# A change to a kernel

A Trainium2 kernel in raw Bass. Each change is traced through the code before it is run; then its result is given, and at the end why.

## The inputs

The reference program's inputs, by name, type and shape:

~~~text
L0_attn_x: float32 [4, 512, 128]
L0_attn_W_qkv: float32 [4, 128, 3072]
L0_attn_W_r: float32 [4, 128, 1024]
L0_attn_W_o: float32 [4, 1024, 128]
L0_attn_u: float32 [16, 64]
L0_attn_v: float32 [16, 64]
L0_attn_ln1_g: float32 [4, 128]
L0_attn_ln1_b: float32 [4, 128]
L0_attn_W_ff1: float32 [4, 128, 512]
L0_attn_b_ff1: float32 [4, 512]
L0_attn_W_ff2: float32 [4, 512, 128]
L0_attn_b_ff2: float32 [4, 128]
L0_attn_ln2_g: float32 [4, 128]
L0_attn_ln2_b: float32 [4, 128]
L0_ffn_gate_wi: float32 [128, 512]
L0_ffn_gate_bi: float32 [512]
L0_ffn_gate_wo: float32 [512, 128]
L0_ffn_gate_bo: float32 [128]
L0_ffn_exp_wi: float32 [8, 128, 512]
L0_ffn_exp_bi: float32 [8, 512]
L0_ffn_exp_wo: float32 [8, 512, 128]
L0_ffn_exp_bo: float32 [8, 128]
L0_c: float32 [4, 128]
L0_wmod: float32 [128, 768]
~~~

## The kernel

This version passes the check below. Parts that the changes do not touch are left out, as marked.

~~~python
import collections
from contextlib import ExitStack
import numpy as np
import concourse.bass as bass
from concourse import mybir
# ... lines 6 to 11 stand in the diff
P = 128
EPS = 1e-5
SELU_SCALE = 1.0507009873554805
SELU_ALPHA = 1.6732632423543772
def wait_alone(engine, signal, value):
    engine.wait_ge(signal, value)
    engine.nop(nofuse=True)
def places(fills, first_bank):
    on, found = [0, 0], {}
    for n, key in enumerate(fills):
        bank = (n + first_bank) % 2
        on[bank] += 1
# ... lines 24 to 30 stand in the diff
    DH = 64
# ... lines 32 to 38 stand in the diff
    QS = DH ** -0.5
    HEADS = 2 * PAIRS
    STEPS = PAIRS * KT
    LAST = PAIRS - 1
    QR = 32
# ... lines 44 to 55 left out
    FIRST, FIRST_ON = places([("kr", i) for i in range(L * PAIRS)] + [("c", 0), ("k", 0), ("q", 0), ("v", 0)], 0)
    BODY, BODY_ON = places([key for keys in FILLS_AT for key in keys], len(FIRST) % 2)
    END, END_ON = places([("h1", 0)] + [("f1", f) for f in range(FT)] + [("f2", 0), ("f2", 1)], 0)
    FILLS = len(BODY)
    ITEMS = L * B
# ... lines 61 to 67 stand in the diff
    with ctx:
        def sb(name, shape, dt=F32):
            return ctx.enter_context(nc.sbuf_tensor(name, shape, dt))
        def ps(name, banks=1):
            return ctx.enter_context(nc.psum_tensor(name, [P, banks * 512], F32))
        def sem(name):
            return ctx.enter_context(nc.semaphore(name))
        X = sb("X", [P, NT * D])
        H = sb("H", [P, (B + 1) * KT * D])
        HTC = sb("HTC", [P, S])
        MOD = sb("MOD", [P, B, 3 * D])
        CT = sb("CT", [P, B])
        CE = sb("CE", [P, B])
# ... lines 81 to 91 stand in the diff
        QL = sb("QL", [P, 2, S], F32R)
        KH = sb("KH", [P, 2, S], F32R)
        KL = sb("KL", [P, 2, S], F32R)
        KR = sb("KR", [P, 2, S])
        KS = sb("KS", [P, S])
        QF = sb("QF", [P, S])
        ONE = sb("ONE", [P, P], F32R)
        CRP = sb("CRP", [P, 2, S], F32R)
        WC = sb("WC", [P, L, HEADS])
        VV = sb("VV", [P, 4, KT, P])
        PR = sb("PR", [P, 4, 2, S])
        TR = sb("TR", [P, 2, KT, 2 * KT, KT, QR])
        PT = sb("PT", [P, 2, KT, 2, KT, P])
        VEC = sb("VEC", [P, 2, S])
        F = sb("F", [P, FT, S])
        Y = sb("Y", [P, KT, D])
        Z = sb("Z", [P, KT, D])
        YT = sb("YT", [P, S])
        ST = sb("ST", [P, NT, 6])
        MV = sb("MV", [P, NT, 2])
        VE = sb("VE", [P, NT])
        RS = sb("RS", [P, NT])
        HALF = sb("HALF", [P, NT])
        MIN = sb("MIN", [P, 4, 2])
        SUM = sb("SUM", [P, 4, 2])
        RC = sb("RC", [P, 4, 2])
        tr0 = TR[:, 0].rearrange("p a b c d -> p (a b c d)")
        tr1 = TR[:, 1].rearrange("p a b c d -> p (a b c d)")
        pt0 = PT[:, 0].rearrange("p a b c d -> p (a b c d)")
        pr = PR[:, :, :, :].rearrange("p a b c -> p (a b c)")
        WR = tr0.rearrange("p (l n) -> p l n", l=L)
        RT = tr1[:, 0:S]
        KRS = PT[:, :].rearrange("p s i h k n -> p (s i h k n)").rearrange("p (l a n) -> p l a n", l=2, a=PAIRS)
        UV = pr[:, 0:2 * HD].rearrange("p (a b) -> p a b", a=2)
# ... lines 126 to 153 stand in the diff
        FB = [SB[i // 2][:, i % 2 * 512:i % 2 * 512 + 512] for i in range(4)]
        ld_x, ld_c, ld_k, ld_moe, ld_ewo = (sem(n) for n in ("ld_x", "ld_c", "ld_k", "ld_moe", "ld_ewo"))
        ld_w = [sem(f"w{i}") for i in range(3)]
        ld_r = sem("ld_r")
        ld_kr = [sem(f"kr{i}") for i in range(2)]
        ld_o, ld_wo, ld_rt, ld_h = (sem(n) for n in ("ld_o", "ld_wo", "ld_rt", "ld_h"))
        ld_t = [sem(f"t{i}") for i in range(2)]
        ident_ok = sem("ident_ok")
        dve_ok = sem("dve_ok")
        var_ok, rstd_ok = sem("var_ok"), sem("rstd_ok")
        exp_c, cb_ok, mod_ok, mod_in = sem("exp_c"), sem("cb_ok"), sem("mod_ok"), sem("mod_in")
        norm_ok, tr_ok, tr_in = sem("norm_ok"), sem("tr_ok"), sem("tr_in")
        wc_ok, htc_ok, zero_ok = sem("wc_ok"), sem("htc_ok"), sem("zero_ok")
        ks_ok, kh_ok, k_ok, ql_ok = (sem(n) for n in ("ks_ok", "kh_ok", "k_ok", "ql_ok"))
        th_ok, c_out = sem("th_ok"), sem("c_out")
        kr_out = [sem(f"kr_out{i}") for i in range(2)]
        terms_d = nc.dram_tensor("key_terms", [L, PAIRS, 4, S], F32).ap()
        kr_d = nc.dram_tensor("keys_of_positions", [L, P, PAIRS, S], F32).ap()
        fill_ok = sem("fill_ok")
        bank_in = [sem(f"bank{i}_in") for i in range(2)]
        score_ok, min_ok, exp_ok, rec_ok, prob_ok = (sem(n) for n in ("score_ok", "min_ok", "exp_ok", "rec_ok", "prob_ok"))
        turn_ok = sem("turn_ok")
        mv_in = [[sem(f"mv{i}{half}_in") for half in "ab"] for i in range(2)]
# ... lines 177 to 184 stand in the diff
            return it * (FILLS // 2) + (FIRST_ON[k] + 1)
        def item_before(it):
            return ((it + (B - 1)) & (B - 1)) + (it < 1)
        def on_act_probs(n):
            return n % KT == 2
# ... lines 190 to 195 left out
        def _(sp):
            xt = x_d.rearrange("b (t p) d -> p (b t) d", p=P)
            ot = out_d.rearrange("b (t p) d -> p b t d", p=P)
            sp.dma_start(CT[:, :], c_d).then_inc(ld_c, 16)
            sp.dma_start(WM[:, :], wmod_d).then_inc(ld_c, 16)
            sp.dma_start(X[:, :].rearrange("p (t d) -> p t d", d=D), xt).then_inc(ld_x, 16)
# ... lines 202 to 259 left out
            def load_item(l, it, nl, before={}, after={}):
                steps = sp.snap(it * STEPS)
                pairs = sp.snap(it * PAIRS)
                for p in range(PAIRS):
                    if p in before:
                        before[p]()
                    if p == 5:
                        wait_alone(sp, fill_ok, fills_before(it) + BODY["h1", 0][0])
                        wait_alone(sp, h2_ok, it + 1)
                        sp.dma_start(Y[:, :, :].rearrange("p a b -> p (a b)"), H[:, bass.ts(sp.snap((it + 1) & (B - 1)), S)]).then_inc(ld_h, 16)
                    wait_alone(sp, turn_ok, steps + (p * KT + 2))
                    wait_alone(sp, pv_ok, pairs + (p + 1))
                    move(p - 1)
                    wait_alone(sp, score_ok, steps * 2 + (p + 1) * KT * 2)
# ... lines 274 to 290 stand in the diff
                next_o(l, it)
                with sp.Fori(1, B - 1) as b:
                    load_item(l, sp.snap(l * B + b), l)
                it = sp.snap(l * B + (B - 1))
                nl = sp.snap((l + 1) & (L - 1))
                load_item(l, it, nl, after={1: lambda: next_w(nl, it, 0), 4: lambda: next_w(nl, it, 1)})
                next_w(nl, it, 2)
            sp.wait_ge(turn_ok, ITEMS * STEPS + 2)
            sp.wait_ge(pv_ok, ITEMS * PAIRS + 1)
            move(LAST)
            sp.wait_ge(ld_kr[0], 16 * (2 + ITEMS * PAIRS // 2))
            sp.wait_ge(ld_kr[1], 16 * (1 + ITEMS * PAIRS // 2))
            for i in range(2):
# ... lines 304 to 319 stand in the diff
            pool.wait_ge(ident_ok, 1)
            nc.gpsimd.affine_select(out=ident[:, :], in_=ident[:, :], compare_op=ALU.not_equal, fill=1.0, base=0,
# ... lines 322 to 327 stand in the diff
            def rstd(n, tiles):
                pool.wait_ge(var_ok, n)
                nc.gpsimd.tensor_tensor(RS[:, 0:tiles], VE[:, 0:tiles], HALF[:, 0:tiles], ALU.pow).then_inc(rstd_ok, 1)
            def sum_k(p, pairs, loads, table, on_bank):
                _, k, m = table["k", p]
                wait_alone(pool, ld_kr[p % 2], loads + (p // 2 + 1) * 16)
                wait_alone(pool, bank_in[k], on_bank[k] + m)
                nc.gpsimd.tensor_tensor(KS[:, :], KS[:, :], KR[:, p % 2, :], ALU.add).then_inc(ks_ok, 1)
# ... lines 336 to 338 left out
            def low_k(p, pairs):
                wait_alone(pool, kh_ok, pairs + (p + 1))
                nc.gpsimd.tensor_tensor(KL[:, p % 2, :], KS[:, :], KH[:, p % 2, :].bitcast(F32), ALU.subtract).then_inc(k_ok, 1)
            def low_q(p, table, on_bank):
                _, k, m = table["q", p]
                wait_alone(pool, bank_in[k], on_bank[k] + m)
                nc.gpsimd.tensor_tensor(QL[:, p % 2, :], QF[:, :], QH[:, p % 2, :].bitcast(F32), ALU.subtract).then_inc(ql_ok, 1)
            def probs(n, steps):
                wait_alone(pool, rec_ok, steps + (n + 2))
                for h in range(2):
                    pr = PR[:, n % 4, h, :]
                    last = nc.gpsimd.tensor_scalar(pr, pr, RC[:, n % 4, h:h + 1], 1.0, ALU.mult, ALU.mult)
# ... lines 351 to 395 left out
                            affine(i, it, slot, params)
            probs(STEPS - 1, (ITEMS - 1) * STEPS)
            rstd(2 * L * B + 2, KT)
            for i in range(2):
                affine(i, ITEMS, B - 1, (L + 1) * (16 * LOADS_O))
# ... lines 401 to 407 stand in the diff
            nc.scalar.activation(CE[:, :], CT[:, :], ACT.Exp, scale=-1.0).then_inc(exp_c, 1)
            def take_fill(key, table, fills, pairs):
                kind, p = key
                n, k, _ = table[key]
                bank = PJ[k]
                act.wait_ge(fill_ok, fills + n)
                if kind == "k":
                    if table is BODY:
                        wait_alone(act, k_ok, pairs + p)
                    nc.scalar.mul(KS[:, :], bank[:, :], -QS).then_inc(bank_in[k], 1)
                elif kind == "q":
# ... lines 419 to 422 left out
                    nc.scalar.activation(QF[:, :], bank[:, :], ACT.Identity, bias=U[:, c:c + 1]).then_inc(bank_in[k], 1)
# ... lines 424 to 448 left out
            with act.Fori(0, ITEMS) as it:
# ... lines 450 to 452 left out
                for n in range(STEPS):
# ... lines 454 to 458 left out
                    for h in range(2):
                        nc.scalar.activation(PR[:, n % 4, h, :], SB[n % 2][:, h * 512:h * 512 + 512], ACT.Exp,
                                             bias=MIN[:, n % 4, h:h + 1], scale=-1.0, accum_out=SUM[:, n % 4, h:h + 1]
# ... lines 462 to 465 left out
                    if on_act_probs(n - 1):
                        act.wait_ge(rec_ok, steps + (n + 1))
                        for h in range(2):
                            pr = PR[:, (n - 1) % 4, h, :]
                            ins = nc.scalar.mul(pr, pr, RC[:, (n - 1) % 4, h:h + 1])
                        ins.then_inc(act_ok, 1)
            for p in range(PAIRS, PAIRS + 3):
                take_vec(p - 3, (ITEMS - 1) * PAIRS)
# ... lines 474 to 489 stand in the diff
            def norm_stats(src, tiles, link, n):
                for t in range(tiles):
                    last = v.bn_stats(ST[:, t, :], src[:, t * D:(t + 1) * D])
                link(last)
                for t in range(tiles):
                    last = v.bn_aggr(MV[:, t, :], ST[:, t, :])
                link(last)
                v.tensor_scalar(VE[:, 0:tiles], MV[:, 0:tiles, 1], EPS, None, ALU.add).then_inc(var_ok, 1)
                wait_alone(dve, rstd_ok, n)
            def normalise(dst, src, tiles, link):
                for t in range(tiles):
                    last = v.tensor_scalar(dst[:, t * D:(t + 1) * D], src[:, t * D:(t + 1) * D], MV[:, t, 0:1],
                                           RS[:, t:t + 1], ALU.subtract, ALU.mult)
                link(last)
            def row(ap):
                return ap.unsqueeze(1).to_broadcast([P, KT, D])
            def tk(ap):
                return ap.rearrange("p (t d) -> p t d", d=D)
            def chain(base):
                n = [0]
                def link(ins):
                    n[0] += 1
                    ins.then_inc(dve_ok, 1)
                    if isinstance(base, int):
                        dve.wait_ge(dve_ok, base + n[0])
                    else:
                        wait_alone(dve, dve_ok, base + n[0])
                return link, n
# ... lines 518 to 585 left out
            LINKS = 4
# ... lines 587 to 635 left out
            _, k, _ = FIRST["c", 0]
# ... lines 637 to 640 left out
            with dve.Fori(0, ITEMS) as it:
# ... lines 642 to 647 left out
                links = dve.snap(it * LINKS + before)
# ... lines 649 to 658 left out
                assert n1[0] == LINKS, n1
            reciprocals(STEPS - 1, (ITEMS - 1) * STEPS)
            for n in range(STEPS - 2, STEPS):
                turn(n, (ITEMS - 1) * (STEPS - PAIRS), (ITEMS - 1) * PAIRS, (ITEMS - 1) * (PAIRS // 2 * MOVED))
# ... lines 663 to 669 stand in the diff
            end = (ITEMS + 1) * LINKS + before + B - 1
            def bank_total(table, key):
                return on_bank_before(table[key][1], ITEMS) + table[key][2]
            for n in (0, 1, 2, 3, 4, 7, 5, 6, 8):
                finish(n, ITEMS, B - 1, link, END, fills_before(ITEMS))
# ... lines 675 to 758 stand in the diff
            def mod_rows(n):
                for b in range(B):
                    i = n * B + b
                    if i >= 2:
                        pe.wait_ge(mod_in, i - 1)
                    mm(PJ[b % 2][:, 0:3 * D], CB[:, b, :], WM[:, n * 3 * D:(n + 1) * 3 * D], start=True, stop=True
                       ).then_inc(mod_ok, 1)
            def transposes(bank, src):
                for t in range(KT):
                    last = nc.tensor.transpose(bank[:, t * P:(t + 1) * P], src[:, t * P:(t + 1) * P], ident[:, :])
# ... lines 769 to 772 left out
            def part(key, table, fills, on_bank):
                kind, p = key
                n, k, m = table[key]
                bank = PJ[k]
                pe.wait_ge(bank_in[k], on_bank[k] + (m - 1))
                if kind in ("q", "k"):
                    c = (0 if kind == "q" else HD) + p % PAIRS * P
                    ins = mm(bank[:, :], WQKV[:, c:c + P], HTC[:, :], start=True, stop=True)
                elif kind == "v":
                    c = 2 * HD + p % PAIRS * P
                    for q in range(KT):
                        ins = mm(bank[:, q * P:(q + 1) * P], HTC[:, q * P:(q + 1) * P], WQKV[:, c:c + P],
                                 start=True, stop=True)
                elif kind == "kr":
                    l, p = divmod(p, PAIRS)
                    ins = mm(bank[:, :], WR[:, l, p * P:(p + 1) * P], RT[:, :], start=True, stop=True)
# ... lines 789 to 898 left out
            pe.wait_ge(ld_o, (L + 1) * 16 * LOADS_O)
            for key in END:
                if key[0] == "h1":
                    pe.wait_ge(h1_ok, ITEMS + 1)
                if key == ("f1", 0):
                    _, j, c = END["h1", 0]
                    pe.wait_ge(bank_in[j], on_bank[j] + c)
                part(key, END, fills_before(ITEMS), on_bank)
            for k in range(2):
                pe.wait_ge(bank_in[k], on_bank_before(k, ITEMS) + END_ON[k])
            mod_rows(1)
            for b in range(B):
                pe.wait_ge(norm_ok, B + b + 1)
                if b >= 2:
# ... lines 913 to 945 stand in the diff
    a = {k: np.asarray(x) for k, x in inputs.items()}
    B, S, D = a["L0_attn_x"].shape
    L = a["L0_attn_W_qkv"].shape[0]
    FT = a["L0_attn_b_ff1"].shape[1] // P
    E = a["L0_ffn_exp_bi"].shape[0]
# ... lines 951 to 953 left out
    enc = np.concatenate([np.sin(ang), np.cos(ang)], axis=-1).astype(np.float32)
    g = lambda n: a["L0_" + n]
    arrays = [
        g("attn_x"), g("attn_W_qkv"), g("attn_W_r"), g("attn_W_o"),
        g("attn_u").reshape(-1, P).T, np.stack([g("attn_u").reshape(-1), g("attn_v").reshape(-1)]),
# ... lines 959 to 965 stand in the diff
    sent, args = {}, []
    for i, x in enumerate(arrays):
        x = np.ascontiguousarray(x)
        sent[f"in_{i}"] = x
        args.append(nc.dram_tensor(f"in_{i}", x.shape, mybir.dt.from_np(x.dtype), kind="ExternalInput").ap())
# ... lines 971 to 974 left out
~~~

## The check

Each version is built for the chip and then run in the instruction-level simulator with its race detector on. The run must end, and the outputs must be finite and agree with the reference within bounds. A version can fail by a data race, a semaphore race, a deadlock, NaN or inf, wrong values, a read of memory that it has not written, or a refusal by the build. The simulator fills memory that was never written with NaN and refuses most reads of bytes that still belong to an earlier tile. The race detector takes semaphore waits and drains, with what follows from them, as order. Queue order serves between TensorE's matmuls and transposes, except in the row-tile case below; on another engine it does not order a compute instruction's write after an earlier compute instruction's read, whatever the distance. It also counts as data races, when nothing orders them, two engines on one PSUM bank and 32-partition quadrant, reads included; two matmuls from different row tiles of one tiling mode into one bank and quadrant; and two Pool instructions in which different Q7 cores both read or both write the same 16 partitions, the cores being counted from each operand's start partition. A wait on an engine's compute instruction covers its earlier compute instructions. Most reads of SBUF or PSUM bytes last written under another tensor's name are refused, padding included.

## Change 1, to the kernel above

~~~diff
--- before.py
+++ after.py
@@ -6,6 +6,7 @@
 F32 = mybir.dt.float32
 F32R = mybir.dt.float32r
 U32 = mybir.dt.uint32
+I32 = mybir.dt.int32
 ALU = mybir.AluOpType
 ACT = mybir.ActivationFunctionType
 AX_X = mybir.AxisListType.X
@@ -24,7 +25,7 @@
         found[key] = (n + 1, bank, on[bank])
     return found, on
 def adaln_block(nc, x_d, wqkv_d, wr_d, wo_d, u_d, uv_d, ln1g_d, ln1b_d, wf1_d, bf1_d, wf2_d, bf2_d, ln2g_d, ln2b_d,
-                gwi_d, gbi_d, gwo_d, gbo_d, ewi_d, ebi_d, ewo_d, ebo_d, c_d, wmod_d, rt_d, out_d):
+                gwi_d, gbi_d, gwo_d, gbo_d, ew_d, ewo_d, c_d, wmod_d, rt_d, out_d):
     B, S, D = x_d.shape
     L, _, QKV = wqkv_d.shape
     HD = QKV // 3
@@ -32,7 +33,7 @@
     PAIRS = HD // P
     DF = wf1_d.shape[2]
     FT = DF // P
-    E = ewi_d.shape[0]
+    E, _, WW = ew_d.shape
     KT = S // P
     NT = B * KT
     STEPS = PAIRS * 2 * KT
@@ -61,7 +62,13 @@
     assert FILLS % 2 == 0 and len(FIRST) % 2 == 0 and PAIRS % 2 == 0
     assert B & (B - 1) == 0 and L & (L - 1) == 0 and FT == 4
     LOG_B = B.bit_length() - 1
-    UNITS = E + 1
+    GT = 2 * P
+    CAPACITY = NT * P
+    GROUPS = (2 * NT * P - E) // GT + E
+    RW = 2 * D + 4
+    NOWHERE = 2.0 ** 17
+    THRESHOLDS = CAPACITY // GT
+    CLEARED = (E * CAPACITY + 2 * GT) // ITEMS * RW // P
     LNP = 5
     LOADS_O = 8
     ctx = ExitStack()
@@ -81,11 +88,12 @@
         CB = sb("CB", [P, B, P])
         WM = sb("WM", [P, 6 * D])
         WQKV = sb("WQKV", [P, QKV])
-        WO = sb("WO", [P, PAIRS, D])
-        WF1 = sb("WF1", [P, DF])
-        WF2 = sb("WF2", [P, FT, D])
+        WP = sb("WP", [P, PAIRS * D + DF + FT * D + LNP * D])
+        WO = WP[:, 0:PAIRS * D].rearrange("p (a d) -> p a d", d=D)
+        WF1 = WP[:, PAIRS * D:PAIRS * D + DF]
+        WF2 = WP[:, PAIRS * D + DF:PAIRS * D + DF + FT * D].rearrange("p (a d) -> p a d", d=D)
+        LN = WP[:, PAIRS * D + DF + FT * D:].rearrange("p (n d) -> p n d", d=D)
         BF1 = sb("BF1", [P, FT])
-        LN = sb("LN", [P, LNP, D])
         U = sb("U", [P, PAIRS])
         ident = sb("ident", [P, P])
         QH = sb("QH", [P, 2, S], F32R)
@@ -126,28 +134,47 @@
         WRV = pr[:, 2 * HD:3 * HD]
         TERM_HIGH, TERM_LOW = (F[0:L * HEADS, n, :].bitcast(F32R) for n in range(2))
         EWO = tr0.rearrange("p (e f d) -> p e f d", e=E, f=FT)
-        EWI = pr.rearrange("p (e f) -> p e f", e=E)
+        WT = pr[:, 0:4 * WW].rearrange("p (s c) -> p s c", s=4)
         HID = PT[:, 1].rearrange("p a b c d -> p (a b c d)").rearrange("p (s f n) -> p s f n", s=2, f=FT)
         HT = pt0[:, 0:B * S]
         EX = pt0[:, B * S:B * S + FT * S].rearrange("p (f n) -> p f n", f=FT)
         RL = F
-        ACC = Z
+        ROW = [at[:, 0:2 * KT * RW].rearrange("p (t k c) -> p t k c", t=KT, k=2) for at in (WQKV, WP)]
+        GR = WQKV[:, 0:8 * RW].rearrange("p (s h c) -> p s h c", s=4, h=2)
+        HIDG = HID.rearrange("p s f n -> p s (f n)")[:, :, 0:FT * GT].rearrange("p s (f n) -> p s f n", f=FT)
+        XT = YT[:, :].rearrange("p (s n) -> p s n", s=2)
+        OUTR = Z[:, :, :].rearrange("p (s h) d -> p s h d", s=2)
         GWI = tr1[:, 0:DF]
         GWO = tr1[:, DF:DF + FT * D].rearrange("p (f d) -> p f d", f=FT)
         at = DF + FT * D
-        EBO = tr1[:, at:at + E * D].rearrange("p (e d) -> p e d", e=E)
-        at += E * D
         GBO = tr1[:, at:at + D]
         GBI = tr1[:, at + D:at + D + FT]
         at += D + FT
-        EBI = tr1[:, at:at + E * FT].rearrange("p (e f) -> p e f", e=E)
+        def small(*shape):
+            nonlocal at
+            n = int(np.prod(shape))
+            flat = tr1[:, at:at + n]
+            at += n
+            names = "abcd"[:len(shape)]
+            return flat.rearrange(f"p ({' '.join(names)}) -> p {' '.join(names)}", **dict(zip(names, shape)))
+        BEFORE, ONES = small(P), small(P)
+        HIT, SEEN, MARK = small(2, KT * 2, E), small(2, 2 * KT + 1, E), small(KT * 2, E)
+        RANK, SPOT, SPOTU = small(KT, E), small(KT * 2), small(B, KT * 2).bitcast(U32)
+        BASE, FIRST_BASE, COUNT, ENDS = small(E), small(E), small(E), small(E)
+        STEP, EDGE, UPTO, WORK = small(THRESHOLDS), small(E, THRESHOLDS), small(E, E), small(E, E)
+        NTH, PLACE = small(GROUPS), small(2)
+        PAST, PICK = small(GROUPS, E), small(GROUPS, E)
+        WHO, SINCE, LEFT, FROM = small(GROUPS), small(GROUPS), small(GROUPS), small(GROUPS)
+        REAL, SPARE = small(GROUPS, 2), small(GROUPS, 2)
+        KEEP, TRASH, DEST = (small(GROUPS, 2).bitcast(U32) for n in range(3))
+        TABLE = small(2, GROUPS).bitcast(I32)
+        assert at <= 8 * KT * P
         TOP = sb("TOP", [P, KT, 8])
         TIX = sb("TIX", [P, KT, 8], U32)
         TIF = sb("TIF", [P, KT, 8])
-        W12 = sb("W12", [P, KT, 2, E])
         WS = sb("WS", [P, KT, 2])
-        WG = sb("WG", [P, KT, E])
         IOTA = sb("IOTA", [P, E])
+        ZERO = sb("ZERO", [P, CLEARED // 5])
         SB = [ps(f"SB{i}", 2) for i in range(2)]
         PVB, OAC = ps("PVB"), ps("OAC")
         PJ = [ps(f"PJ{i}") for i in range(2)]
@@ -177,8 +204,15 @@
         act_ok = sem("act_ok")
         pv_ok, vec_in, o_ok, o_in = (sem(n) for n in ("pv_ok", "vec_in", "o_ok", "o_in"))
         yn_ok, ys_ok, h1_ok, zn_ok, zs_ok, h2_ok = (sem(n) for n in ("yn_ok", "ys_ok", "h1_ok", "zn_ok", "zs_ok", "h2_ok"))
-        e1_ok, ee_ok, er_ok, et_ok, eh_ok, e2_ok, ey_ok, fin_ok, st_out = (
-            sem(n) for n in ("e1_ok", "ee_ok", "er_ok", "et_ok", "eh_ok", "e2_ok", "ey_ok", "fin_ok", "st_out"))
+        e1_ok, ee_ok, er_ok, et_ok, eh_ok, e2_ok, ey_ok, st_out = (
+            sem(n) for n in ("e1_ok", "ee_ok", "er_ok", "et_ok", "eh_ok", "e2_ok", "ey_ok", "st_out"))
+        x_ok, const_ok, pj_in, seen_ok, rk_ok, rk_in, row_ok, mark_ok, spot_ok = (
+            sem(n) for n in ("x_ok", "const_ok", "pj_in", "seen_ok", "rk_ok", "rk_in", "row_ok", "mark_ok", "spot_ok"))
+        table_ok, xt_ok, sum_out, x_out, clear_out = (sem(n) for n in ("table_ok", "xt_ok", "sum_out", "x_out", "clear_out"))
+        rows_out = [sem(f"rows{i}_out") for i in range(2)]
+        ld_g = [sem(f"g{i}") for i in range(4)]
+        rows_d = nc.dram_tensor("expert_rows", [E * CAPACITY + 2 * GT, RW], F32).ap()
+        sums_d = nc.dram_tensor("sums", [NT * P + P, D], F32).ap()
         def fills_before(it):
             return it * FILLS + len(FIRST)
         def on_bank_before(k, it):
@@ -274,17 +308,25 @@
                     load_terms(l if p + 2 < PAIRS else nl, (p + 2) % PAIRS)
                     wait_alone(sp, ks_ok, pairs + (p + 2))
                     load_kr(l if p + 3 < PAIRS else nl, (p + 3) % PAIRS)
+                    if p == 5:
+                        clear(it)
                     if p in after:
                         after[p]()
             def next_w(l, it, i):
                 wait_alone(sp, fill_ok, fills_before(it) + (i and BODY["v", (4, LAST)[i - 1]][0]))
                 load_w(l, i)
+            def clear(it):
+                n = (E * CAPACITY + 2 * GT) // ITEMS
+                sp.dma_start(rows_d[bass.ds(sp.snap(it * n), n), :].rearrange("r c -> (r c)").rearrange("(p n) -> p n", p=P
+                                                                                                        ).rearrange("p (a n) -> p a n", a=5),
+                             ZERO[:, :].unsqueeze(1).to_broadcast([P, 5, CLEARED // 5])).then_inc(clear_out, 16)
             def next_wo(l, it):
                 wait_alone(sp, o_ok, it + 1)
                 load_wo(l)
             def next_o(l, it):
                 wait_alone(sp, h2_ok, it + 2)
                 load_o(l)
+            sp.wait_ge(ident_ok, 4)
             with sp.Fori(0, L) as l:
                 it = sp.snap(l * B)
                 load_item(l, it, l, {2: lambda: next_wo(l, it)})
@@ -304,16 +346,28 @@
                 sp.wait_ge(ld_t[i], 16 * (1 + ITEMS * PAIRS // 2))
             sp.wait_ge(o_ok, ITEMS + 1)
             for dst, src in ((GWI, gwi_d), (GWO, gwo_d.rearrange("(a p) d -> p a d", p=P)), (GBI, gbi_d),
-                             (EBI, ebi_d), (GBO, gbo_d.partition_broadcast(P)),
-                             (EBO, ebo_d.rearrange("e d -> (e d)").partition_broadcast(P).rearrange("p (e d) -> p e d", e=E))):
+                             (GBO, gbo_d.partition_broadcast(P))):
                 sp.dma_start(dst, src).then_inc(ld_moe, 16)
-            sp.dma_start(EWI, ewi_d.rearrange("e p f -> p e f")).then_inc(ld_ewo, 16)
             for e in range(E):
                 sp.dma_start(EWO[:, e], ewo_d[e].rearrange("(a p) d -> p a d", p=P)).then_inc(ld_ewo, 16)
-            for g in range(B):
-                sp.wait_ge(fin_ok, g + 1)
-                sp.dma_start(ot[:, g], X[:, g * S:(g + 1) * S].rearrange("p (t d) -> p t d", d=D)).then_inc(st_out, 16)
-            sp.wait_ge(st_out, 16 * B)
+            sp.wait_ge(clear_out, 16 * ITEMS)
+            sp.wait_ge(x_ok, B)
+            sp.dma_start(sums_d[NT * P:, :], ZERO[:, 0:D]).then_inc(x_out, 16)
+            sp.dma_start(sums_d[0:NT * P, :].rearrange("(t p) d -> p t d", p=P), X[:, :].rearrange("p (t d) -> p t d", d=D)
+                         ).then_inc(x_out, 16)
+            sp.wait_ge(table_ok, 1)
+            for i in range(2):
+                sp.wait_ge(rows_out[i], 16 * 2 * KT * (B // 2))
+            for i in range(GROUPS):
+                if i >= 4:
+                    sp.wait_ge(ey_ok, i - 3)
+                e = sp.value_load(TABLE[0:1, 0, i:i + 1], min_val=0, max_val=E - 1)
+                sp.dma_start(WT[:, i % 4, :], ew_d[bass.ds(e, 1)].rearrange("o p c -> p (o c)")).then_inc(ld_g[i % 4], 16)
+                at = sp.value_load(TABLE[0:1, 1, i:i + 1], min_val=0, max_val=E * CAPACITY)
+                sp.dma_start(GR[:, i % 4], rows_d[bass.ds(at, GT), :].rearrange("(h p) c -> p h c", p=P)).then_inc(ld_g[i % 4], 16)
+            sp.wait_ge(sum_out, 32 * GROUPS)
+            sp.dma_start(out_d.rearrange("b s d -> (b s) d"), sums_d[0:NT * P, :]).then_inc(st_out, 16)
+            sp.wait_ge(st_out, 16)
         @block.gpsimd
         def _(pool):
             nc.gpsimd.memset(ident[:, :], 0.0).then_inc(ident_ok, 1)
@@ -322,6 +376,7 @@
                                     pattern=[[-1, P]], channel_multiplier=1).then_inc(ident_ok, 1)
             nc.gpsimd.iota(IOTA[:, :], [[1, E]], base=0, channel_multiplier=0,
                            allow_small_or_imprecise_dtypes=True).then_inc(ident_ok, 1)
+            nc.gpsimd.memset(ZERO[:, :], 0.0)
             nc.gpsimd.memset(HALF[:, :], -0.5).then_inc(ident_ok, 1)
             nc.gpsimd.memset(tr1[:, S:], 0.0)
             pool.wait_ge(ident_ok, 4)
@@ -401,7 +456,51 @@
             rstd(2 * L * B + 3, KT)
             for i in range(2, 4):
                 affine(i, ITEMS, B - 1, (L + 1) * (16 * LOADS_O))
+            pool.wait_ge(o_ok, ITEMS + 1)
+            nc.gpsimd.memset(ONES, 1.0).then_inc(const_ok, 1)
+            pool.wait_ge(const_ok, 1)
+            nc.gpsimd.affine_select(out=BEFORE, in_=ONES, compare_op=ALU.is_gt, fill=0.0, base=0,
+                                    pattern=[[1, P]], channel_multiplier=-1).then_inc(const_ok, 1)
+            nc.gpsimd.iota(NTH, [[1, GROUPS]], base=0, channel_multiplier=0, allow_small_or_imprecise_dtypes=True)
+            nc.gpsimd.iota(PLACE, [[P, 2]], base=0, channel_multiplier=1, allow_small_or_imprecise_dtypes=True).then_inc(const_ok, 1)
             rstd(2 * L * B + 4, NT)
+            for i in range(3):
+                pool.wait_ge(ld_w[i], 16 * (L + 1))
+            def copies(b):
+                pool.wait_ge(norm_ok, B + b + 1)
+                if b >= 2:
+                    pool.wait_ge(rows_out[b % 2], 16 * 2 * KT)
+                h = H[:, b * S:(b + 1) * S].rearrange("p (t d) -> p t d", d=D)
+                nc.gpsimd.memset(ROW[b % 2][:, :, :, 2 * D + 1:], 0.0)
+                for k in range(2):
+                    nc.gpsimd.tensor_copy(ROW[b % 2][:, :, k, 0:D], h)
+                nc.gpsimd.iota(ROW[b % 2][:, :, :, 2 * D].bitcast(U32), [[P, KT], [0, 2]], base=b * S, channel_multiplier=1
+                               ).then_inc(mark_ok, 1)
+            for b in range(2):
+                copies(b)
+            for b in range(B):
+                pool.wait_ge(mark_ok, b + 1)
+                pool.wait_ge(row_ok, b + 1)
+                pool.wait_ge(spot_ok, b + 1)
+                for t in range(KT):
+                    for k in range(2):
+                        i = t * 2 + k
+                        pool.indirect_dma_start(
+                            out=rows_d, out_offset=bass.IndirectOffsetOnAxis(ap=SPOTU[:, b, i:i + 1], axis=0),
+                            in_=ROW[b % 2][:, t, k, :], in_offset=None, bounds_check=E * CAPACITY - 1, oob_is_err=False
+                        ).then_inc(rows_out[b % 2], 16)
+                if b + 2 < B:
+                    copies(b + 2)
+            pool.wait_ge(x_out, 32)
+            for i in range(GROUPS):
+                pool.wait_ge(ey_ok, i + 1)
+                if i >= 1:
+                    pool.wait_ge(sum_out, 32 * i)
+                for h in range(2):
+                    pool.indirect_dma_start(
+                        out=sums_d, out_offset=bass.IndirectOffsetOnAxis(ap=DEST[:, i, h:h + 1], axis=0),
+                        in_=OUTR[:, i % 2, h, :], in_offset=None, bounds_check=NT * P + P - 1, oob_is_err=True,
+                        compute_op=ALU.add).then_inc(sum_out, 16)
         @block.scalar
         def _(act):
             act.wait_ge(ld_c, 32)
@@ -474,16 +573,24 @@
             for key in END:
                 if on_act(key):
                     take_fill(key, END, fills_before(ITEMS), 0)
-            act.wait_ge(ld_moe, 16 * 6)
-            with act.Fori(0, B) as g:
-                tiles = act.snap(g * (UNITS * FT))
-                for j in range(UNITS * FT):
-                    u, f = divmod(j, FT)
-                    bias = GBI[:, f:f + 1] if u == 0 else EBI[:, u - 1, f:f + 1]
-                    act.wait_ge(e1_ok, tiles + (j + 1))
-                    act.wait_ge(eh_ok, tiles + (j + 1))
-                    nc.scalar.activation(EX[:, j % 4, :], FB[j % 4][:, :], ACT.Exp, bias=bias).then_inc(ee_ok, 1)
-                    nc.scalar.activation(RL[:, j % 4, :], FB[j % 4][:, :], ACT.Relu, bias=bias).then_inc(er_ok, 1)
+            act.wait_ge(ld_moe, 16 * 4)
+            for j in range(B * FT):
+                f = j % FT
+                act.wait_ge(e1_ok, j + 1)
+                act.wait_ge(eh_ok, j + 1)
+                nc.scalar.activation(EX[:, j % 4, :], FB[j % 4], ACT.Exp, bias=GBI[:, f:f + 1]).then_inc(ee_ok, 1)
+                nc.scalar.activation(RL[:, j % 4, :], FB[j % 4], ACT.Relu, bias=GBI[:, f:f + 1]).then_inc(er_ok, 1)
+            for i in range(GROUPS):
+                for half in range(2):
+                    j = B * FT + 2 * i + half
+                    act.wait_ge(e1_ok, j + 1)
+                    act.wait_ge(eh_ok, j + 1)
+                    for kind, out, signal in ((ACT.Exp, EX, ee_ok), (ACT.Relu, RL, er_ok)):
+                        for c in range(2):
+                            cols = slice(c * GT, (c + 1) * GT)
+                            ins = nc.scalar.activation(out[:, j % 4, cols], FB[j % 4][:, cols], kind,
+                                                       bias=WT[:, i % 4, DF + 2 * half + c:DF + 2 * half + c + 1])
+                        ins.then_inc(signal, 1)
         @block.vector
         def _(dve):
             v = nc.vector
@@ -663,7 +770,7 @@
             def add_branch(b):
                 x, branch = tk(X[:, b * S:(b + 1) * S]), tk(H[:, b * S:(b + 1) * S])
                 link(v.tensor_tensor(branch, branch, row(MOD[:, b, 2 * D:3 * D]), ALU.mult))
-                return v.tensor_tensor(x, x, branch, ALU.add)
+                v.tensor_tensor(x, x, branch, ALU.add).then_inc(x_ok, 1)
             link, n1 = chain(ITEMS * LINKS + before)
             for b in range(B - 1):
                 add_branch(b)
@@ -675,84 +782,148 @@
             wait_alone(dve, h2_ok, ITEMS + 2)
             link, n2 = chain(end)
             dve.wait_ge(dve_ok, end)
-            link(add_branch(B - 1))
+            add_branch(B - 1)
+            dve.wait_ge(x_ok, B)
             take_mod(1)
             modulated(2 * L * B + 4, link)
             take_transposed()
             dve.wait_ge(tr_in, B)
             signed_gate(link)
-            before2 = end + n2[0]
-            dve.wait_ge(ld_moe, 16 * 6)
+            dve.wait_ge(ld_moe, 16 * 4)
             dve.wait_ge(ident_ok, 4)
-            for signal, n in ((er_ok, 4), (eh_ok, 4), (ey_ok, 1)):
+            dve.wait_ge(const_ok, 3)
+            for signal, n in ((er_ok, 4), (eh_ok, 4)):
                 dve.sem_inc(signal, n)
-            TILES = UNITS * FT
-            y, acc = Y[:, :, :], ACC[:, :, :]
-            GLINKS = 8 + UNITS - 1
-            with dve.Fori(0, B) as g:
-                tiles = dve.snap(g * TILES)
-                links = dve.snap(g * GLINKS + before2)
-                link, n3 = chain(links)
-                def capped(j):
-                    dve.wait_ge(ee_ok, tiles + (j + 1))
-                    e = EX[:, j % 4, :]
-                    v.tensor_scalar(e, e, 1.0, -1.0, ALU.min, ALU.add).then_inc(et_ok, 1)
-                def selu(j):
-                    u, f = divmod(j, FT)
-                    if u >= 2 and f == 0:
-                        dve.wait_ge(e2_ok, g * UNITS + (u - 1))
-                    wait_alone(dve, et_ok, tiles + (j + 1))
-                    dve.wait_ge(er_ok, tiles + (j + 5))
-                    v.scalar_tensor_tensor(out=HID[:, u % 2, f, :], in0=EX[:, j % 4, :], scalar=SELU_ALPHA,
-                                           in1=RL[:, j % 4, :], op0=ALU.mult, op1=ALU.add).then_inc(eh_ok, 1)
-                def top2():
-                    for t in range(KT):
-                        last = v.max(TOP[:, t, :], Y[:, t, :])
-                    link(last)
-                    for t in range(KT):
-                        last = v.max_index(TIX[:, t, :], TOP[:, t, :], Y[:, t, :])
-                    link(last)
-                    v.tensor_copy(TIF[:, :, :], TIX[:, :, :])
-                    link(v.tensor_tensor(WS[:, :, 0:1], TOP[:, :, 0:1], TOP[:, :, 1:2], ALU.add))
-                    link(v.reciprocal(WS[:, :, 1:2], WS[:, :, 0:1]))
-                    link(v.tensor_tensor(TOP[:, :, 0:2], TOP[:, :, 0:2], WS[:, :, 1:2].to_broadcast([P, KT, 2]), ALU.mult))
-                    for t in range(KT):
-                        for k in range(2):
-                            last = v.tensor_scalar(W12[:, t, k, :], IOTA[:, :], TIF[:, t, k:k + 1], TOP[:, t, k:k + 1],
-                                                   ALU.is_equal, ALU.mult)
-                    link(last)
-                    link(v.tensor_tensor(WG[:, :, :], W12[:, :, 0, :], W12[:, :, 1, :], ALU.add))
-                def take_out(u):
-                    dve.wait_ge(e2_ok, g * UNITS + (u + 1))
-                    bias = GBO[:, :] if u == 0 else EBO[:, u - 1, :]
-                    ins = v.scalar_tensor_tensor(out=y, in0=tk(PJ[u % 2][:, :]), scalar=SELU_SCALE, in1=row(bias),
-                                                 op0=ALU.mult, op1=ALU.add)
-                    ins.then_inc(ey_ok, 1)
-                    wait_alone(dve, ey_ok, g * UNITS + (u + 2))
-                    if u == 0:
-                        top2()
-                        return
-                    for t in range(KT):
-                        w = WG[:, t, u - 1:u]
-                        if u == 1:
-                            last = v.tensor_scalar(ACC[:, t, :], Y[:, t, :], w, None, ALU.mult)
-                        else:
-                            last = v.scalar_tensor_tensor(out=ACC[:, t, :], in0=Y[:, t, :], scalar=w,
-                                                          in1=ACC[:, t, :], op0=ALU.mult, op1=ALU.add)
-                    link(last)
-                for j in range(TILES):
+            v.tensor_scalar(STEP, IOTA[:, 0:THRESHOLDS], float(GT), None, ALU.mult)
+            v.tensor_scalar(FIRST_BASE, IOTA[:, :], float(CAPACITY), -NOWHERE, ALU.mult, ALU.add)
+            v.tensor_scalar(BASE, IOTA[:, :], float(CAPACITY), -NOWHERE, ALU.mult, ALU.add)
+            v.memset(SEEN.rearrange("p a b c -> p (a b c)"), 0.0)
+            link(v.tensor_tensor(UPTO, IOTA[:, :].unsqueeze(2).to_broadcast([P, E, E]),
+                                 IOTA[:, :].unsqueeze(1).to_broadcast([P, E, E]), ALU.is_ge))
+            y = Y[:, :, :]
+            def capped(j):
+                dve.wait_ge(ee_ok, j + 1)
+                e = EX[:, j % 4, :]
+                v.tensor_scalar(e, e, 1.0, -1.0, ALU.min, ALU.add).then_inc(et_ok, 1)
+            def selu(j, hidden):
+                wait_alone(dve, et_ok, j + 1)
+                dve.wait_ge(er_ok, j + 5)
+                v.scalar_tensor_tensor(out=hidden, in0=EX[:, j % 4, :], scalar=SELU_ALPHA,
+                                       in1=RL[:, j % 4, :], op0=ALU.mult, op1=ALU.add).then_inc(eh_ok, 1)
+            def gate_tiles(b):
+                for f in range(FT):
+                    j = b * FT + f
                     capped(j)
-                    if j >= 1:
-                        selu(j - 1)
-                    if j % FT == FT - 1 and j >= 2 * FT - 1:
-                        take_out(j // FT - 1)
-                selu(TILES - 1)
-                take_out(UNITS - 1)
-                gate = MOD[:, :, :].rearrange("p b d -> p (b d)")[:, bass.ts(g * 3 + 2, D)]
-                link(v.tensor_tensor(acc, acc, gate.unsqueeze(1).to_broadcast([P, KT, D]), ALU.mult))
-                x = X[:, bass.ts(g, S)]
-                v.tensor_tensor(x, x, ACC[:, :, :].rearrange("p a b -> p (a b)"), ALU.add).then_inc(fin_ok, 1)
-                assert n3[0] == GLINKS, n3
+                    if f >= 1:
+                        selu(j - 1, HID[:, b % 2, f - 1, :])
+                if b >= 2:
+                    dve.wait_ge(e2_ok, b - 1)
+                selu(b * FT + FT - 1, HID[:, b % 2, FT - 1, :])
+            def best_two(b):
+                dve.wait_ge(e2_ok, b + 1)
+                v.scalar_tensor_tensor(out=y, in0=tk(PJ[b % 2][:, :]), scalar=SELU_SCALE, in1=row(GBO),
+                                       op0=ALU.mult, op1=ALU.add).then_inc(pj_in, 1)
+                wait_alone(dve, pj_in, b + 1)
+                for t in range(KT):
+                    last = v.max(TOP[:, t, :], Y[:, t, :])
+                link(last)
+                for t in range(KT):
+                    last = v.max_index(TIX[:, t, :], TOP[:, t, :], Y[:, t, :])
+                link(last)
+                link(v.tensor_copy(TIF[:, :, :], TIX[:, :, :]))
+                hit = HIT[:, b % 2].rearrange("p (t k) e -> p t k e", k=2)
+                for k in range(2):
+                    last = v.tensor_tensor(hit[:, :, k, :], TIF[:, :, k:k + 1].to_broadcast([P, KT, E]),
+                                           IOTA[:, :].unsqueeze(1).to_broadcast([P, KT, E]), ALU.is_equal)
+                link(last)
+                v.tensor_tensor(SEEN[:, b % 2, KT:2 * KT, :], hit[:, :, 0, :], hit[:, :, 1, :], ALU.add).then_inc(seen_ok, 1)
+                link(v.tensor_tensor(WS[:, :, 0:1], TOP[:, :, 0:1], TOP[:, :, 1:2], ALU.add))
+                link(v.reciprocal(WS[:, :, 1:2], WS[:, :, 0:1]))
+                link(v.tensor_tensor(TOP[:, :, 0:2], TOP[:, :, 0:2], WS[:, :, 1:2].to_broadcast([P, KT, 2]), ALU.mult))
+                dve.wait_ge(mark_ok, b + 1)
+                for k in range(2):
+                    last = v.tensor_tensor(ROW[b % 2][:, :, k, D:2 * D], row(MOD[:, b, 2 * D:3 * D]),
+                                           TOP[:, :, k:k + 1].to_broadcast([P, KT, D]), ALU.mult)
+                last.then_inc(row_ok, 1)
+            def positions(b):
+                ranks = (PVB, OAC)[b % 2]
+                dve.wait_ge(rk_ok, b + 1)
+                link(v.tensor_tensor(RANK, ranks[:, 0:KT * E].rearrange("p (t e) -> p t e", e=E),
+                                     BASE.unsqueeze(1).to_broadcast([P, KT, E]), ALU.add))
+                v.tensor_tensor(BASE, BASE, ranks[:, KT * E:(KT + 1) * E], ALU.add).then_inc(rk_in, 1)
+                mark, hit = (at.rearrange("p (t k) e -> p t k e", k=2) for at in (MARK, HIT[:, b % 2]))
+                for k in range(2):
+                    last = v.tensor_tensor(mark[:, :, k, :], hit[:, :, k, :], RANK, ALU.mult)
+                link(last)
+                link(v.tensor_reduce(SPOT, MARK, AX_X, ALU.add))
+                v.tensor_scalar(SPOTU[:, b, :], SPOT, NOWHERE, None, ALU.add).then_inc(spot_ok, 1)
+            for b in range(B):
+                gate_tiles(b)
+                if b >= 1:
+                    best_two(b - 1)
+                if b >= 2:
+                    positions(b - 2)
+            positions(B - 2)
+            best_two(B - 1)
+            positions(B - 1)
+            dve.wait_ge(rk_in, B)
+            link(v.tensor_tensor(COUNT, BASE, FIRST_BASE, ALU.subtract))
+            link(v.tensor_tensor(EDGE, COUNT.unsqueeze(2).to_broadcast([P, E, THRESHOLDS]),
+                                 STEP.unsqueeze(1).to_broadcast([P, E, THRESHOLDS]), ALU.is_gt))
+            link(v.tensor_reduce(ENDS, EDGE, AX_X, ALU.add))
+            link(v.tensor_tensor(WORK, UPTO, ENDS.unsqueeze(1).to_broadcast([P, E, E]), ALU.mult))
+            link(v.tensor_reduce(ENDS, WORK, AX_X, ALU.add))
+            link(v.tensor_tensor(PAST, NTH.unsqueeze(2).to_broadcast([P, GROUPS, E]),
+                                 ENDS.unsqueeze(1).to_broadcast([P, GROUPS, E]), ALU.is_ge))
+            v.tensor_reduce(WHO, PAST, AX_X, ALU.add)
+            link(v.tensor_tensor(PICK, PAST, ENDS.unsqueeze(1).to_broadcast([P, GROUPS, E]), ALU.mult))
+            link(v.tensor_reduce(SINCE, PICK, AX_X, ALU.max))
+            link(v.tensor_tensor(SINCE, NTH, SINCE, ALU.subtract))
+            link(v.tensor_scalar(SINCE, SINCE, float(GT), None, ALU.mult))
+            v.tensor_scalar(TABLE[:, 0, :], WHO, float(E - 1), None, ALU.min)
+            v.tensor_tensor(PICK, IOTA[:, :].unsqueeze(1).to_broadcast([P, GROUPS, E]),
+                            WHO.unsqueeze(2).to_broadcast([P, GROUPS, E]), ALU.is_equal)
+            link(v.scalar_tensor_tensor(out=FROM, in0=WHO, scalar=float(CAPACITY), in1=SINCE, op0=ALU.mult, op1=ALU.add))
+            v.tensor_scalar(TABLE[:, 1, :], FROM, float(E * CAPACITY), None, ALU.min).then_inc(table_ok, 1)
+            link(v.tensor_tensor(PICK, PICK, COUNT.unsqueeze(1).to_broadcast([P, GROUPS, E]), ALU.mult))
+            link(v.tensor_reduce(LEFT, PICK, AX_X, ALU.add))
+            link(v.tensor_tensor(LEFT, LEFT, SINCE, ALU.subtract))
+            link(v.tensor_tensor(REAL, LEFT.unsqueeze(2).to_broadcast([P, GROUPS, 2]),
+                                 PLACE.unsqueeze(1).to_broadcast([P, GROUPS, 2]), ALU.is_gt))
+            v.tensor_scalar(KEEP, REAL, float(2 * CAPACITY - 1), None, ALU.mult)
+            link(v.tensor_scalar(SPARE, REAL, -1.0, 1.0, ALU.mult, ALU.add))
+            link(v.tensor_scalar(LEFT, PLACE[:, 0:1].to_broadcast([P, GROUPS]), float(NT * P), None, ALU.add))
+            link(v.tensor_tensor(TRASH, SPARE, LEFT.unsqueeze(2).to_broadcast([P, GROUPS, 2]), ALU.mult))
+            def rows_turned(i):
+                dve.wait_ge(tr_ok, 1 + B + i + 1)
+                v.tensor_copy(XT[:, i % 2, :], (PVB, OAC)[i % 2][:, 0:GT]).then_inc(xt_ok, 1)
+            def group_tiles(i):
+                for half in range(2):
+                    capped(B * FT + 2 * i + half)
+                dve.wait_ge(e2_ok, B + max(i - 1, 0))
+                for half in range(2):
+                    selu(B * FT + 2 * i + half, HIDG[:, i % 2, 2 * half:2 * half + 2, :].rearrange("p f n -> p (f n)"))
+            def products(i):
+                out = OUTR[:, i % 2]
+                if i >= 2:
+                    dve.wait_ge(sum_out, 32 * (i - 1))
+                dve.wait_ge(e2_ok, B + i + 1)
+                bias = WT[:, i % 4, DF + FT:]
+                v.scalar_tensor_tensor(out=out, in0=PJ[i % 2][:, 0:GT].rearrange("p (h d) -> p h d", d=D), scalar=SELU_SCALE,
+                                       in1=bias.unsqueeze(1).to_broadcast([P, 2, D]), op0=ALU.mult, op1=ALU.add).then_inc(pj_in, 1)
+                link(v.tensor_tensor(DEST[:, i, :], GR[:, i % 4, :, 2 * D].bitcast(U32), KEEP[:, i, :], ALU.bitwise_and))
+                v.tensor_tensor(DEST[:, i, :], DEST[:, i, :], TRASH[:, i, :], ALU.bitwise_or)
+                wait_alone(dve, pj_in, B + i + 1)
+                v.tensor_tensor(out, out, GR[:, i % 4, :, D:2 * D], ALU.mult).then_inc(ey_ok, 1)
+            rows_turned(0)
+            rows_turned(1)
+            group_tiles(0)
+            for i in range(GROUPS):
+                if i + 2 < GROUPS:
+                    rows_turned(i + 2)
+                if i + 1 < GROUPS:
+                    group_tiles(i + 1)
+                products(i)
         @block.tensor
         def _(pe):
             mm = nc.tensor.matmul
@@ -913,33 +1084,82 @@
                     pe.wait_ge(tr_in, b - 1)
                 transposes((PVB, OAC)[b % 2], H[:, b * S:(b + 1) * S]).then_inc(tr_ok, 1)
             pe.wait_ge(tr_in, B)
-            pe.wait_ge(ld_moe, 16 * 6)
-            TILES = UNITS * FT
-            with pe.Fori(0, B) as g:
-                tiles = pe.snap(g * TILES)
-                def hidden(u):
-                    if u == 1:
-                        pe.wait_ge(ld_ewo, 16 * (E + 1))
+            pe.wait_ge(ld_moe, 16 * 4)
+            pe.wait_ge(const_ok, 3)
+            def gate_hidden(b):
+                for f in range(FT):
+                    j = b * FT + f
+                    pe.wait_ge(er_ok, j + 1)
+                    mm(FB[j % 4], GWI[:, f * P:(f + 1) * P], HT[:, b * S:(b + 1) * S], start=True, stop=True).then_inc(e1_ok, 1)
+            def gate_second(b):
+                pe.wait_ge(eh_ok, (b + 1) * FT + 4)
+                if b >= 2:
+                    pe.wait_ge(pj_in, b - 1)
+                for q in range(KT):
                     for f in range(FT):
-                        j = u * FT + f
-                        pe.wait_ge(er_ok, tiles + (j + 1))
-                        w = GWI[:, f * P:(f + 1) * P] if u == 0 else EWI[:, u - 1, f * P:(f + 1) * P]
-                        mm(FB[j % 4][:, :], w, HT[:, bass.ts(g, S)], start=True, stop=True).then_inc(e1_ok, 1)
-                def second(u):
-                    pe.wait_ge(eh_ok, tiles + ((u + 1) * FT + 4))
-                    if u != 1:
-                        pe.wait_ge(ey_ok, g * UNITS + max(u, 1))
-                    for q in range(KT):
-                        for f in range(FT):
-                            w = GWO[:, f, :] if u == 0 else EWO[:, u - 1, f, :]
-                            last = mm(PJ[u % 2][:, q * P:(q + 1) * P], HID[:, u % 2, f, q * P:(q + 1) * P], w,
-                                      start=(f == 0), stop=(f == FT - 1))
-                    last.then_inc(e2_ok, 1)
-                hidden(0)
-                for u in range(UNITS):
-                    if u + 1 < UNITS:
-                        hidden(u + 1)
-                    second(u)
+                        last = mm(PJ[b % 2][:, q * P:(q + 1) * P], HID[:, b % 2, f, q * P:(q + 1) * P], GWO[:, f, :],
+                                  start=(f == 0), stop=(f == FT - 1))
+                last.then_inc(e2_ok, 1)
+            def ranks(b):
+                bank = (PVB, OAC)[b % 2]
+                pe.wait_ge(seen_ok, b + 1)
+                if b >= 2:
+                    pe.wait_ge(rk_in, b - 1)
+                seen = SEEN[:, b % 2].rearrange("p t e -> p (t e)")
+                for back in range(KT + 1):
+                    at = (KT - back) * E
+                    last = mm(bank[:, 0:(KT + 1) * E], BEFORE if back == 0 else ONES, seen[:, at:at + (KT + 1) * E],
+                              start=(back == 0), stop=(back == KT))
+                last.then_inc(rk_ok, 1)
+            gate_hidden(0)
+            for b in range(B):
+                if b + 1 < B:
+                    gate_hidden(b + 1)
+                gate_second(b)
+                if b >= 1:
+                    ranks(b - 1)
+            ranks(B - 1)
+            def turned(i):
+                bank = (PVB, OAC)[i % 2]
+                pe.wait_ge(ld_g[i % 4], (i // 4 + 1) * 32)
+                if i < 2:
+                    pe.wait_ge(rk_in, B - 1 + i)
+                else:
+                    pe.wait_ge(xt_ok, i - 1)
+                for h in range(2):
+                    last = nc.tensor.transpose(bank[:, h * P:(h + 1) * P], GR[:, i % 4, h, 0:D], ident[:, :])
+                last.then_inc(tr_ok, 1)
+            def hidden(i):
+                pe.wait_ge(xt_ok, i + 1)
+                for f in range(FT):
+                    j = B * FT + 2 * i + f // 2
+                    if f % 2 == 0:
+                        pe.wait_ge(er_ok, j + 1)
+                    ins = mm(FB[j % 4][:, f % 2 * GT:(f % 2 + 1) * GT], WT[:, i % 4, f * P:(f + 1) * P],
+                             XT[:, i % 2, :], start=True, stop=True)
+                    if f % 2:
+                        ins.then_inc(e1_ok, 1)
+            def second(i):
+                e = pe.value_load(TABLE[0:1, 0, i:i + 1], min_val=0, max_val=E - 1)
+                pe.wait_ge(eh_ok, B * FT + 2 * (i + 1) + 4)
+                pe.wait_ge(pj_in, B + i - 1)
+                weights = EWO.rearrange("p e f d -> p (e f d)")
+                for h in range(2):
+                    for f in range(FT):
+                        last = mm(PJ[i % 2][:, h * P:(h + 1) * P], HIDG[:, i % 2, f, h * P:(h + 1) * P],
+                                  weights[:, bass.ds(e * FT * D + f * D, D)], start=(f == 0), stop=(f == FT - 1))
+                last.then_inc(e2_ok, 1)
+            pe.wait_ge(table_ok, 1)
+            pe.wait_ge(ld_ewo, 16 * E)
+            turned(0)
+            turned(1)
+            hidden(0)
+            for i in range(GROUPS):
+                if i + 2 < GROUPS:
+                    turned(i + 2)
+                if i + 1 < GROUPS:
+                    hidden(i + 1)
+                second(i)
 def kernel(**inputs):
     import concourse.bacc as _bacc
     from concourse.bass_utils import run_bass_kernel_spmd as _run
@@ -959,7 +1179,8 @@
         g("attn_ln1_g"), g("attn_ln1_b"), g("attn_W_ff1"), g("attn_b_ff1").reshape(L, FT, P).transpose(0, 2, 1),
         g("attn_W_ff2"), g("attn_b_ff2"), g("attn_ln2_g"), g("attn_ln2_b"),
         g("ffn_gate_wi"), g("ffn_gate_bi").reshape(FT, P).T, g("ffn_gate_wo"), g("ffn_gate_bo"),
-        g("ffn_exp_wi"), g("ffn_exp_bi").reshape(E, FT, P).transpose(2, 0, 1), g("ffn_exp_wo"), g("ffn_exp_bo"),
+        np.concatenate([g("ffn_exp_wi"), g("ffn_exp_bi").reshape(E, FT, P).transpose(0, 2, 1),
+                        np.broadcast_to(g("ffn_exp_bo")[:, None, :], (E, P, D))], axis=2), g("ffn_exp_wo"),
         g("c").T, g("wmod"), enc.T,
     ]
     nc = _bacc.Bacc("TRN2", target_bir_lowering=False, num_devices=1)
~~~

### Trace

1. Diff in order.
 - Constants GT, CAPACITY, GROUPS, RW, CLEARED.
 - WO, WF1, WF2 and LN become slices of WP.
 - New views: ROW and GR in WQKV/WP, WT in `pr`, routing tables in tr1, XT in YT, OUTR in Z. New tensor ZERO, new semaphores, DRAM tensors rows_d and sums_d.
 - SP: `clear(it)` per item, copy of X to sums_d, table-driven loads, final copy out.
 - Pool: constants, row copies, scatter to rows_d, accumulating scatter to sums_d.
 - ACT: tiles per gate block and per group.
 - DVE: `add_branch` with x_ok, routing, group work.
 - PE: gate, ranks, turned/hidden/second.
 - Host: `ew_d` concatenated.

2. Shapes. EWO fills tr0 (4096), so E=8. KRS gives PAIRS=8, WR gives L=4, and HT plus EX in pt0 gives B=4, S=512. Then CAPACITY=2048, ITEMS=16, RW=260, WW=644. GROUPS is 4088//256+8=23, the largest possible sum of ceilings over 4096 rows. One clear is 16896/16=1056 rows. CLEARED=1056*260/128=2145, divisible by 5 into 429, which covers `ZERO[:, 0:D]`. ROW and GR need 2080 of 3072 (WQKV) and ROW 2080 of 2688 (WP). WT needs 2576 of 4096. The tr1 tables end at 2813, under the assert's 4096.

3. ZERO: is it written before the first clear? Its memset precedes the HALF memset that brings ident_ok to 4, and SP waits for 4. Closed.

4. add_branch: link count still B-1 before `end`, and x_ok reaches 4. DVE and SP wait for x_ok B. Closed.

5. WP reuse: Pool affine reads LN, then `copies(1)` writes ROW[1]. Between them stands norm_ok B+2, which DVE raises after its h2_ok ITEMS+2 wait. For WQKV, `ld_w[i]` at 16*(L+1) covers the last prefetch. Closed on the printed lines.

6. ranks. back=0 uses tiles KT..2KT with BEFORE (k<m); back=1..4 uses ONES with the window shifted down, whose padding tiles are zero from the memset. Column block KT thus gets the total. RANK adds e*2048-2^17+running, and SPOT plus 2^17 is the row. Everything is exact in fp32. HIT slot (b-1)%2 is rewritten after positions(b-3), whose MARK products are linked. SEEN is rewritten after rk_ok. Bank reuse waits rk_in b-1. Closed.

7. HID: does gate_tiles(2) write HID[0,0..2] before its own e2_ok wait? best_two(0), one trip earlier on DVE, already waited e2_ok 1; for b=3, best_two(1) waited 2. Closed.

8. Tables. ENDS is a cumulative ceiling, WHO counts ENDS<=g, and SINCE is the rest times 256. Spare groups have WHO=8: TABLE clamps to 7 and to row 16384; LEFT is at most 0, so REAL=0. Rows 16384..16639 lie below 16896. KEEP mask 4095 keeps token ids up to 2047. Each dependent pair has a link between. Closed.

9. Group pipeline. SP loads group 4 after ey_ok 1; products(0) needs second(0), which needs eh_ok 22 = 4 seeds + 16 + 2. PE turned(4) at i=2 therefore finds its data. XT slot i%2 is rewritten after tr_ok of turned(i), behind hidden(i-2) on PE. PJ: second(0) waits pj_in 3, second(1) waits 4, second(22) waits 25. OUTR slot: sum_out 32*(i-1). No cycle found in the first, middle or last trip.

10. Pool and copies: ROW[0] for b=2 waits `rows_out[0]` 128, the eight scatters of b=0. DVE best_two(2) needs mark_ok 3, whose copies(2) needs spot_ok 1 from positions(0), already past. No deadlock.

11. rows_d has three users: SP clears, Pool scatters, SP gathers. The gathers wait for all of clear_out and rows_out. Do the scatters wait for the clears? The only consumer of clear_out is SP's `sp.wait_ge(clear_out, 16 * ITEMS)`. Pool waits `mark_ok`, `row_ok`, `spot_ok` before `indirect_dma_start(out=rows_d`. These come from Pool and DVE. Could DVE carry the edge? Its SP-fed wait in the changed lines is ld_moe 64, but those four DMAs are issued before SP's clear_out wait. x_ok flows towards SP, and Pool's x_out wait stands after all scatters. clear_out is a new name, so unchanged hidden lines cannot wait on it.

12. Do the bytes overlap? Clear 13 covers rows 13728..14783, and expert 7 begins at 14336, so its first token lands in it. Other experts land in earlier clears, equally unwaited. In time the clears are long done, but a later DMA's completion is no proof: the Trainium skill's DMA page says completion is not FIFO per issuing engine and that the completion semaphore is the ordering. Two DRAM writes to the same rows stand unordered.

13. sums_d: Pool issues h=0 and h=1 for a group with no wait between. Real tokens differ within one expert. Trash rows are 2048+p for both halves, though. In a spare group, or one with fewer than 128 rows left, both halves accumulate into the same trash row at once. The wait `32 * i` stands only between groups. The DMA page says to wait for the earlier DMA's semaphore around any accumulate. The values added are zero and the rows are never output, so values survive, but the accesses are unordered.

14. Values otherwise: gate times weight is carried in ROW[D:2D], bias and SELU_SCALE as before, padding rows zero. WT matches the host's wi, bi, bo order. Build: DVE gets at most one PSUM input, and Pool none.

15. Weighing: steps 11 and 13 are both unordered DRAM writes, and step 11 holds on every schedule. They turn into a report only if the detector follows indirect DRAM destinations, which leaves room for a pass. The arithmetic and the pipeline look sound. The forecast is a data race on rows_d, with the trash rows of sums_d next.

Verdict before the run: it fails with a data race (chance of passing: 40 in 100).

### Result

The version failed with a data race.

~~~text
RaceCondition: Single-core race (core 0)
READ(sums) without proper synchronization with prior op WRITE(sums) that updates sum_out to 16, but this READ only waited on sum_out >= 0. Both are SDMA packets (numbered per (queue, engine) ring, over the whole run, in the order their producers registered them): prior is packet #32 on SWDGE queue 0 (qPoolDynamic) engine 0; current is packet #33 on SWDGE queue 0 (qPoolDynamic) engine 0: same ring (engine 0), but no packet from #32 up to (not including) #33 carries DMB, and a bit on the later packet itself orders nothing before it. Remedy: DMB on the earlier packet (or one between them) if the  [cut]
Prior Instruction I-2393 :  PL DMACopy out=[dt.float32@sums_set:[[128, 2176], [1, 128]]] in=[dt.float32@Z_set:[[512, 128], [1, 128]], dt.uint32@TR_set+6817:[[8192, 128], [1, 1]], R[Pool_val_2175_2391]] queue=qPoolDynamic mode=Copy oob_is_err=True cce_op=AluOpType.add single_packet=False ant_dge_precooked=False  update:S[sum_out]+=16
Current Instruction I-2396 :  PL DMACopy out=[dt.float32@sums_set:[[128, 2176], [1, 128]]] in=[dt.float32@Z_set+128:[[512, 128], [1, 128]], dt.uint32@TR_set+6818:[[8192, 128], [1, 1]], R[Pool_val_2175_2394]] queue=qPoolDynamic mode=Copy oob_is_err=True cce_op=AluOpType.add single_packet=False ant_dge_precooked=False  update:S[sum_out]+=16
~~~

## Trying a fix

Step 13 found it: the prior op is the `h=0` accumulate into `sums`, the current one the `h=1` accumulate, which waited on `sum_out >= 0`. Each half needs the previous half's full 16. Step 11's missing `clear_out` wait is the same slip and is mended too.

~~~diff
--- before.py
+++ after.py
@@ -479,4 +479,5 @@
             for b in range(2):
                 copies(b)
+            pool.wait_ge(clear_out, 16 * ITEMS)
             for b in range(B):
                 pool.wait_ge(mark_ok, b + 1)
@@ -495,7 +496,6 @@
             for i in range(GROUPS):
                 pool.wait_ge(ey_ok, i + 1)
-                if i >= 1:
-                    pool.wait_ge(sum_out, 32 * i)
                 for h in range(2):
+                    pool.wait_ge(sum_out, 32 * i + 16 * h)
                     pool.indirect_dma_start(
                         out=sums_d, out_offset=bass.IndirectOffsetOnAxis(ap=DEST[:, i, h:h + 1], axis=0),
~~~

Every accumulate into `sums` now follows the full completion of the one before, at 16, 32 and so on up to 32 * 23, and the scatters follow all 16 clears. No wait asks for a later increment, so no deadlock appears: the clears are issued inside SP's item loop. The totals that DVE and SP await are unchanged. The run stopped at an early accumulate, so a later fault in the group pipeline could still be hidden. Chance of passing: 77 in 100.

The patched version passed the check.

The patch cures the fault for the check, but the patched version was not run on a chip. Groups with 128 or more real rows left, whose halves hit distinct rows, are now ordered too. No run tested the `clear_out` wait alone. "the same slip" is false: `ld_moe` already carried that order. "up to 32 * 23" is wrong for Pool's waits: the last accumulate awaits 32 * 22 + 16 = 720, and SP alone awaits 736.

## Why change 1 failed

The DMA page's rule decides: an accumulate reads its destination and writes it later, and another write landing in between is lost, so overlapping ones need the earlier DMA's semaphore. Before the change DVE summed through `ACC` in SBUF, its steps linked. Group 0 likely had under 128 real rows; the indices are not printed. Padding adds cleared zeros, and only `sums_d[0:NT * P, :]` is copied out, so no harm to the output follows.

On a chip. Only the checker objects to this; by the code and the pages no harm to the result on a chip follows (not run).

The trace in hindsight. Step 13 found the real pair, but the final forecast put `rows_d` first. Step 12 is false: "a later DMA's completion is no proof". The DMA page says an increment lands after every earlier write from its SDMA engine; its warning concerns a later k = 1 DMA. The GWI load has 128 partitions, k = 16, and SP issues it after all clears. DVE waits `ld_moe` 64 before any `row_ok` or `spot_ok`, and Pool waits those before scattering. Step 11's "Could DVE carry the edge?" was therefore wrongly dismissed, and step 15's "step 11 holds on every schedule" falls too. The failing run reported nothing on `rows_d`, though all 32 scatters stand before the reported accumulate in Pool's code. The patched version waits for the clears as well, so its pass does not test that point. The report does show that an accumulate's indirect destination is checked.

To carry over. Check that no two accumulating DMAs without a completion wait between them name the same row, and count the spare rows that take the padding. Before calling an earlier DMA unordered, check whether a later 16-engine DMA's awaited semaphore covers it.
